# A change to a kernel

A Trainium2 kernel in raw Bass. Each change is traced through the code before it is run; then its result is given, and at the end why.

## The inputs

From the reference program:

~~~python
kernel_name = 'mk_decoder_postln_d1_seqx_r4_c4b664'
~~~

The reference program's inputs, by name, type and shape:

~~~text
x: float32 [4, 512, 512]
ctx_512: float32 [4, 512, 128]
L0_attn_time_decay: float32 [512]
L0_attn_time_first: float32 [512]
L0_attn_time_mix_key: float32 [1, 1, 512]
L0_attn_time_mix_value: float32 [1, 1, 512]
L0_attn_time_mix_receptance: float32 [1, 1, 512]
L0_attn_Wk: float32 [512, 512]
L0_attn_Wv: float32 [512, 512]
L0_attn_Wr: float32 [512, 512]
L0_attn_Wo: float32 [512, 512]
L0_xattn_Wq: float32 [128, 128]
L0_xattn_Wk: float32 [128, 128]
L0_xattn_gamma_raw: float32 []
L0_ffn_wq: float32 [512, 2048]
L0_ffn_bq: float32 [2048]
L0_ffn_wk: float32 [512, 2048]
L0_ffn_bk: float32 [2048]
L0_ffn_wv: float32 [512, 2048]
L0_ffn_bv: float32 [2048]
L0_ffn_wo: float32 [2048, 512]
L0_ffn_bo: float32 [512]
L0_ffn_ln1_w: float32 [512]
L0_ffn_ln1_b: float32 [512]
L0_ffn_ln2_w: float32 [512]
L0_ffn_ln2_b: float32 [512]
L0_ffn_w_gate: float32 [512, 4]
L0_ffn_we1: float32 [4, 512, 512]
L0_ffn_be1: float32 [4, 512]
L0_ffn_we2: float32 [4, 512, 512]
L0_ffn_be2: float32 [4, 512]
~~~

## The kernel

This version passes the check below. Parts that the changes do not touch are left out, as marked.

~~~python
from contextlib import ExitStack
import numpy as np
# ... lines 3 to 8 stand in the diff
P = 128
B, T, D = 4, 512, 512
C = D // P
TC = T // P
HEADS = 16
GH = 4
NG = HEADS // GH
E = 4
# ... lines 17 to 20 left out
RPG = ROUNDS // NG
KTH = (TOPK - 1) % 8
assert ROUNDS == RPG * NG
EPS = 1e-5
# ... lines 25 to 30 stand in the diff
                  ("ln1w", 4), ("ln1b", 4), ("ln2w", 4), ("ln2b", 4), ("be1", 16), ("gamma", 1)]:
    COL[_name] = _n
    _n += _w
NCOL = _n
def block_a(nc, dram, x1_d, sim_d):
    with ExitStack() as ctx:
        def sb(name, shape):
            return ctx.enter_context(nc.sbuf_tensor(name, shape, F32))
        def sem(name):
            return ctx.enter_context(nc.semaphore(name))
        W = sb("W", [P, 4, C, D])
# ... lines 42 to 45 left out
        xT = sb("xT", [P, C, T + 1])
        xr = sb("xr", [P, TC, D])
# ... lines 48 to 50 left out
        qk = sb("qkA", [P, 2, T])
# ... lines 52 to 69 left out
        z = sb("z", [P, TC, D])
        st = sb("stA", [P, TC, 6])
# ... lines 72 to 75 left out
        x1 = sb("x1A", [P, TC, D])
        ps = ctx.enter_context(nc.psum_tensor("psA", [P, 8, 512], F32))
        E1, E2S, E2, E1S = 0, 1, 2, 3
        Y = 6
# ... lines 80 to 97 left out
        s_y = sem("a_y")
# ... lines 99 to 106 left out
        def _(sp):
            sp.dma_start(xT[:, :, :], dram["xT"][0]).then_inc(s_xT, 16)
            sp.dma_start(vec[:, :], dram["vec"]).then_inc(s_const, 16)
            sp.dma_start(wqk[:, :, :], dram["wqkT"]).then_inc(s_const, 16)
            for i in range(4):
                sp.dma_start(W[:, i, :, :], dram["W"][i]).then_inc(s_const, 16)
            sp.sem_inc(s_x1o, 16)
            sp.sem_inc(s_simo, 16)
            with sp.Fori(0, B) as b:
                sp.wait_ge(s_mix, 12 * b + 18)
                sp.dma_start(xT[:, :, :], dram["xT"][(b + 1) % B]).then_inc(s_xT, 16)
                sp.wait_ge(s_sev, 6 * b + 6)
                sp.dma_start(sim_d[b], sim[:, :, :]).then_inc(s_simo, 16)
                sp.wait_ge(s_x1, b + 1)
                sp.dma_start(x1_d[b], x1[:, :, :]).then_inc(s_x1o, 16)
            sp.wait_ge(s_simo, 16 * B + 16)
            sp.wait_ge(s_x1o, 16 * B + 16)
            sp.wait_ge(s_xT, 16 * B + 16)
        @block.gpsimd
        def _(pool):
            nc.gpsimd.memset(mhalf[:, :], -0.5).then_inc(s_half, 1)
            pool.wait_ge(s_half, 1)
            pool.dma_start(cT[:, :], dram["cT"][0]).then_inc(s_cT, 16)
            pool.dma_start(xr[:, :, :], dram["x"][0]).then_inc(s_xr, 16)
            def ev_products(b, c):
# ... lines 132 to 134 left out
                nc.gpsimd.tensor_tensor(ev[:, i, :], ee[:, i, E2S, :], vs[:, i, :], ALU.mult).then_inc(s_ev, 1)
                nc.gpsimd.tensor_tensor(p2[:, i, :], ee[:, i, E2, :], vs[:, i, :], ALU.mult).then_inc(s_ev, 1)
            def sum_products(b, c):
                i = c % 2
                pool.wait_ge(s_scan, 4 * b + c + 1)
                nc.gpsimd.tensor_tensor(q1[:, i, :], ee[:, i, E1, :], Dn[:, i, 0:T], ALU.mult).then_inc(s_pq, 1)
                nc.gpsimd.tensor_tensor(p1[:, i, :], ee[:, i, E1, :], Nm[:, i, 0:T], ALU.mult).then_inc(s_pq, 1)
            with pool.Fori(0, B) as b:
# ... lines 143 to 148 left out
                pool.dma_start(cT[:, :], dram["cT"][(b + 1) % B]).then_inc(s_cT, 16)
# ... lines 150 to 152 left out
                pool.dma_start(xr[:, :, :], dram["x"][(b + 1) % B]).then_inc(s_xr, 16)
            pool.wait_ge(s_cT, 16 * B + 16)
            pool.wait_ge(s_xr, 16 * B + 16)
        @block.scalar
        def _(act):
# ... lines 158 to 160 left out
            act.sem_inc(s_vt, 2)
            def shift_parts(bm, c):
                act.wait_ge(s_mix, 12 * bm + 3 * c + 6)
                for m in range(3):
                    nc.scalar.mul(tmp[:, c % 2, m, :], xT[:, c, 0:T], omm[:, 4 * m + c:4 * m + c + 1]).then_inc(s_sh, 1)
            def chunk(b, c):
# ... lines 167 to 172 left out
                act.drain()
# ... lines 174 to 176 left out
                act.drain()
# ... lines 178 to 183 left out
            with act.Fori(0, B) as b:
# ... lines 185 to 187 left out
                for j in range(2):
                    act.wait_ge(s_sps, 6 * b + j + 1)
                    nc.scalar.copy(qk[:, j, :], ps[:, Y + j, :]).then_inc(s_sev, 1)
# ... lines 191 to 199 left out
        def _(dve):
# ... lines 201 to 205 left out
            v.tensor_scalar(omm[:, :], vec[:, 0:12], -1.0, 1.0, ALU.mult, ALU.add).then_inc(s_pre, 1)
            dve.wait_ge(s_pre, 5)
            v.tensor_scalar(td[:, :], td[:, :], -1.0, None, ALU.mult)
            dve.sem_inc(s_mix, 6)
            dve.sem_inc(s_dg, 2)
            dve.sem_inc(s_rw, 4)
            dve.sem_inc(s_z, 4)
            def mixes(bm):
                for c in range(C):
                    for m in range(3):
                        dve.wait_ge(s_sh, 12 * bm + 3 * c + m + 1)
                        v.scalar_tensor_tensor(mk[:, m, c, :], xT[:, c, 1:T + 1],
                                               vec[:, COL["mix"] + 4 * m + c:COL["mix"] + 4 * m + c + 1],
                                               tmp[:, c % 2, m, :], ALU.mult, ALU.add).then_inc(s_mix, 1)
            def exponents(b, c):
                k = ps[:, 3 * (c % 2), :]
                v.drain()
                dve.wait_ge(s_proj, 12 * b + 3 * c + 1)
                v.tensor_tensor_scan(Mx[:, 1:T + 1], td[:, c:c + 1].to_broadcast([P, T]), k, MX0, ALU.add, ALU.max)
                v.drain()
                v.scalar_tensor_tensor(dg[:, c % 2, 0, :], k, vec[:, COL["first"] + c:COL["first"] + c + 1],
                                       Mx[:, 0:T], ALU.add, ALU.subtract)
                v.scalar_tensor_tensor(dg[:, c % 2, 1, :], Mx[:, 0:T], td[:, c:c + 1], k, ALU.add,
                                       ALU.subtract).then_inc(s_dg, 1)
            def sums(b, c):
# ... lines 231 to 234 left out
                v.tensor_tensor_scan(Nm[:, i, 1:T + 1], ee[:, i, E1S, :], ev[:, i, :], 0.0, ALU.mult,
                                     ALU.add).then_inc(s_scan, 1)
            def outputs(b, c):
                i = c % 2
                v.drain()
# ... lines 240 to 242 left out
                v.drain()
                v.reciprocal(rec[:, :], den[:, :])
                v.scalar_tensor_tensor(num2[:, :], th[:, i, :], 1.0, num[:, :], ALU.add, ALU.mult)
                v.drain()
                v.scalar_tensor_tensor(rw[:, c, :], num2[:, :], 0.5, rec[:, :], ALU.mult,
                                       ALU.mult).then_inc(s_rw, 1)
            dve.wait_ge(s_xT, 16)
            mixes(0)
            with dve.Fori(0, B) as b:
# ... lines 252 to 263 left out
                v.drain()
                dve.wait_ge(s_xr, 16 * b + 16)
                for t in range(TC):
                    dve.wait_ge(s_y, 4 * b + t + 1)
                    v.tensor_tensor(z[:, t, :], ps[:, Y + t % 2, :], xr[:, t, :], ALU.add).then_inc(s_z, 1)
                    v.drain()
                    v.bn_stats(st[:, t, :], z[:, t, :])
                v.drain()
                for t in range(TC):
                    v.bn_aggr(mv[:, t, :], st[:, t, :])
                v.drain()
                v.tensor_scalar(var[:, :], mv[:, :, 1], EPS, None, ALU.add).then_inc(s_var, 1)
                dve.wait_ge(s_x1o, 16 * b + 16)
                dve.wait_ge(s_rstd, b + 1)
                for t in range(TC):
                    ins = v.tensor_scalar(x1[:, t, :], z[:, t, :], mv[:, t, 0:1], rstd[:, t:t + 1],
                                          ALU.subtract, ALU.mult)
                ins.then_inc(s_x1, 1)
        @block.tensor
        def _(pe):
            mm = nc.tensor.matmul
            pe.wait_ge(s_const, 96)
            def project(b, c):
# ... lines 287 to 290 left out
                for m in range(3):
                    for k in range(C):
                        ins = mm(ps[:, 3 * (c % 2) + m, :], W[:, m, k, c * P:(c + 1) * P], mk[:, m, k, :],
                                 start=(k == 0), stop=(k == C - 1))
                    ins.then_inc(s_proj, 1)
            with pe.Fori(0, B) as b:
# ... lines 297 to 299 left out
                for j in range(2):
                    pe.wait_ge(s_z, 4 * b + 3 + j)
                    mm(ps[:, Y + j, :], wqk[:, j, :], cT[:, :], start=True, stop=True).then_inc(s_sps, 1)
                pe.wait_ge(s_sev, 6 * b + 2)
                for t in range(TC):
                    if t >= 2:
                        pe.wait_ge(s_sev, 6 * b + t + 1)
                    mm(ps[:, Y + t % 2, :], qk[:, 0, t * P:(t + 1) * P], qk[:, 1, :], start=True,
# ... lines 308 to 312 left out
                for t in range(TC):
                    if t >= 2:
                        pe.wait_ge(s_z, 4 * b + t + 3)
                    for c in range(C):
                        ins = mm(ps[:, Y + t % 2, :], rw[:, c, t * P:(t + 1) * P], W[:, 3, c, :],
                                 start=(c == 0), stop=(c == C - 1))
# ... lines 319 to 326 stand in the diff
        ident = sb("ident", [P, P])
        rope = sb("rope", [P, 4, T])
        causal = sb("causal", [P, P])
        before = sb("before", [P, TC, E, E])
        bo = sb("bo", [P, D])
        wg = sb("wg", [P, C, E])
# ... lines 333 to 346 stand in the diff
        var = sb("var", [P, TC])
# ... lines 348 to 354 stand in the diff
        sx = Pr
        x1 = Vg
        nmax = sb("nmax", [P, TC])
        rsum = sb("rsum", [P, TC])
# ... lines 359 to 370 stand in the diff
        s_pre = sem("c_pre")
        s_half = sem("c_half")
        s_tkin = sem("c_tkin")
        s_tkdone = sem("c_tkdone")
# ... lines 375 to 377 left out
        s_xAT = sem("c_xAT")
        s_xATe = sem("c_xATe")
        s_var = sem("c_var")
        s_rstd = sem("c_rstd")
# ... lines 382 to 388 stand in the diff
        s_sh = sem("c_sh")
        s_rs = sem("c_rs")
        s_rope = sem("c_rope")
        s_S = sem("c_S")
        s_nm = sem("c_nm")
        s_P = sem("c_P")
        s_Pn = sem("c_Pn")
        s_T = sem("c_T")
        s_PT = sem("c_PT")
        s_PV = sem("c_PV")
# ... lines 399 to 405 stand in the diff
        s_comb = sem("c_comb")
        s_cT = sem("c_cT")
        s_cTe = sem("c_cTe")
        s_h1 = sem("c_h1")
        s_gel = sem("c_gel")
        s_y = sem("c_y")
        s_ye = sem("c_ye")
        s_fin = sem("c_fin")
        s_out = sem("c_out")
        block = ctx.enter_context(nc.Block())
        @block.sync
        def _(sp):
            sp.dma_start(tk[:, :, :], sim_d[0]).then_inc(s_tkin, 16)
            sp.dma_start(sx[:, :, :], sim_d[0]).then_inc(s_xin, 16)
            sp.dma_start(x1[:, :, :], x1_d[0]).then_inc(s_xin, 16)
            for dst, name in [(vec[:, :], "vec"), (ident[:, :], "ident"), (rope[:, :, :], "rope"),
# ... lines 422 to 472 stand in the diff
            act.wait_ge(s_const, 128)
# ... lines 474 to 484 stand in the diff
                bias = vec[:, bass.ds(COL["bq"] + 16 * a + n_head(hh), 1)]
                act.wait_ge(s_QK, 8 * G + 8 + 2 * hh + a + 1)
                act.wait_ge(s_rope, 2 * n + 1 + a)
                A(sh[0:64, a, :], ps[64:128, bank, :], ACT.Identity, bias=bias[64:128, :])
                A(sh[64:128, a, :], ps[0:64, bank, :], ACT.Identity, bias=bias[0:64, :]).then_inc(s_sh, 1)
            def exps(n):
                for t in range(TC):
                    act.wait_ge(s_nm, 4 * n + max(t, 1) + 1)
                    A(Pr[:, t, 0:(t + 1) * P], s_tile(t), ACT.Exp, bias=nmax[:, t:t + 1],
                      accum_out=rsum[:, t:t + 1]).then_inc(s_P, 1)
            def s_tile(t):
                return [ps[:, SA, 0:P], ps[:, SA, P:3 * P], ps[:, SB, 0:3 * P], ps[:, SC, 0:4 * P]][t]
            def pt_out(n):
                act.wait_ge(s_T, 3 * n + 1)
                nc.scalar.copy(PT[:, 0, :], ps[:, SA, :]).then_inc(s_PT, 1)
                act.wait_ge(s_T, 3 * n + 2)
                nc.scalar.copy(PT[:, 1, P:T], ps[:, SB, 0:3 * P])
                nc.scalar.copy(PT[:, 3, 3 * P:T], ps[:, SB, 3 * P:T]).then_inc(s_PT, 1)
# ... lines 503 to 520 stand in the diff
                with act.Fori(0, NG) as g:
                    G = b * NG + g
# ... lines 523 to 528 stand in the diff
                    for hh in range(GH):
                        n = 4 * G + hh
                        exps(n)
                        if hh == 0:
# ... lines 533 to 543 stand in the diff
                    A(lg[:, 2 + 2 * i, :, :], lg[:, 1 + 2 * i, :, :], ACT.Exp).then_inc(s_lgx, 1)
# ... lines 545 to 556 stand in the diff
            dve.wait_ge(s_const, 128)
            dve.wait_ge(s_pre, 1)
            v.tensor_scalar(gam[:, 0:1], gam[:, 2:3], 1.0, 0.125, ALU.add, ALU.mult)
            v.tensor_scalar(gam[:, 1:2], gam[:, 2:3], -0.5, 1.5, ALU.mult, ALU.add)
# ... lines 561 to 566 stand in the diff
                        v.max(m8[:, t, :], tk[:, t, :])
                    v.drain()
                    for t in tiles:
                        v.match_replace(tk[:, t, :], m8[:, t, :], tk[:, t, :], NEG)
                    v.drain()
            def layer_norm(k, src, dst):
                v.drain()
                for t in range(TC):
                    v.bn_stats(st[:, t, :], src[:, t, :])
                v.drain()
                for t in range(TC):
                    v.bn_aggr(mv[:, t, :], st[:, t, :])
                v.drain()
                v.tensor_scalar(var[:, :], mv[:, :, 1], EPS, None, ALU.add).then_inc(s_var, 1)
                dve.wait_ge(s_rstd, k)
                for t in range(TC):
                    ins = v.tensor_scalar(dst[:, t, :], src[:, t, :], mv[:, t, 0:1], rstd[:, t:t + 1],
                                          ALU.subtract, ALU.mult)
                return ins
            def s_tile(t):
                return [ps[:, SA, 0:P], ps[:, SA, P:3 * P], ps[:, SB, 0:3 * P], ps[:, SC, 0:4 * P]][t]
            def rotate(G, g, hh, a):
                n = 4 * G + hh
                bank = PJ + 2 * (hh % 2) + a
                dve.wait_ge(s_sh, 2 * n + a + 1)
                v.scalar_tensor_tensor(rc[:, a, :], ps[:, bank, :], vec[:, bass.ds(COL["bq"] + 16 * a + 4 * g + hh, 1)],
# ... lines 593 to 599 stand in the diff
                        dve.wait_ge(s_S, 4 * n + 2)
                    for t in (t0, t0 + 1):
                        if t0 == 2:
                            dve.wait_ge(s_S, 4 * n + t + 1)
                        diag = s_tile(t)[:, t * P:(t + 1) * P]
                        v.tensor_tensor(diag, diag, causal[:, :], ALU.add)
                    v.drain()
                    for t in (t0, t0 + 1):
                        v.tensor_reduce(nmax[:, t:t + 1], s_tile(t), AX.X, ALU.max, negate=True).then_inc(s_nm, 1)
            def normalise(n):
                for t0 in (0, 2):
                    dve.wait_ge(s_P, 4 * n + t0 + 2)
                    v.reciprocal(rinv[:, t0:t0 + 2], rsum[:, t0:t0 + 2])
                    v.drain()
                    for t in (t0, t0 + 1):
                        ins = v.tensor_scalar(Pr[:, t, 0:(t + 1) * P], Pr[:, t, 0:(t + 1) * P], rinv[:, t:t + 1],
                                              None, ALU.mult)
                ins.then_inc(s_Pn, 1)
            def threshold(k):
                v.drain()
                v.tensor_copy(thr[:, :], m8[:, :, KTH]).then_inc(s_tkdone, 1)
            def adjacency(k):
                for t in range(TC):
                    dve.wait_ge(s_xth, 4 * k + t + 1)
                    v.tensor_scalar(tx[:, t, :], tx[:, t, :], 1.0, None, ALU.add)
                v.drain()
                for t in range(TC):
                    v.scalar_tensor_tensor(sx[:, t, :], sx[:, t, :], thr[:, t:t + 1], tx[:, t, :], ALU.is_ge,
                                           ALU.mult).then_inc(s_xA, 1)
                v.drain()
            def symmetric(k):
                for t in range(TC):
                    dve.wait_ge(s_xAT, 4 * k + t + 1)
                    v.tensor_tensor(tx[:, t, :], ps[:, PJ + t, :], sx[:, t, :], ALU.add).then_inc(s_xATe, 1)
                v.drain()
                for t in range(TC):
                    v.tensor_scalar(tx[:, t, :], tx[:, t, :], gam[:, 0:1], None, ALU.mult)
                v.drain()
                for t in range(TC):
                    v.scalar_tensor_tensor(x2[:, t, :], x1[:, t, :], gam[:, 1:2], tx[:, t, :], ALU.mult, ALU.add)
            dve.wait_ge(s_tkin, 16)
            take_largest(range(TC), ROUNDS)
            threshold(0)
            adjacency(0)
# ... lines 644 to 649 stand in the diff
                with dve.Fori(0, NG) as g:
                    G = b * NG + g
                    dve.wait_ge(s_tkin, 16 * b + 32)
# ... lines 653 to 655 left out
                    for hh in range(GH):
# ... lines 657 to 662 left out
                            rotate(G, g, hh + 1, 1)
                        take_largest([hh], RPG - 2)
                    for t in range(TC):
# ... lines 666 to 671 stand in the diff
                def over(x):
                    return x.rearrange("p (t o) -> p t o", o=1).to_broadcast([P, TC, E])
                dve.wait_ge(s_lg, b + 1)
                v.tensor_copy(lg[:, 0, :, :], ps[:, SA, 0:TC * E].rearrange("p (t e) -> p t e", e=E))
                v.drain()
                v.tensor_reduce(r1[:, 0, :], lg[:, 0, :, :], AX.X, ALU.max)
                v.drain()
                v.tensor_tensor(lg[:, 1, :, :], lg[:, 0, :, :], over(r1[:, 0, :]), ALU.subtract).then_inc(s_lge, 1)
                dve.wait_ge(s_lgx, 2 * b + 1)
                v.tensor_reduce(r1[:, 1, :], lg[:, 2, :, :], AX.X, ALU.add)
                v.drain()
                v.reciprocal(r1[:, 2, :], r1[:, 1, :])
                v.drain()
                v.tensor_tensor(lg[:, 0, :, :], lg[:, 2, :, :], over(r1[:, 2, :]), ALU.mult)
                v.drain()
                v.tensor_reduce(r1[:, 3, :], lg[:, 0, :, :], AX.X, ALU.max)
                for j in range(E):
                    pj = lg[:, 0, :, j:j + 1].to_broadcast([P, TC, E])
                    v.tensor_tensor(cmp_[:, 0, :, :, j], pj, lg[:, 0, :, :], ALU.is_gt)
                    v.tensor_tensor(cmp_[:, 1, :, :, j], pj, lg[:, 0, :, :], ALU.is_equal)
                v.drain()
                v.tensor_tensor(cmp_[:, 2, :, :, :], cmp_[:, 1, :, :, :], before[:, :, :, :], ALU.mult)
                v.tensor_tensor(lg[:, 3, :, :], lg[:, 0, :, :], over(r1[:, 3, :]), ALU.subtract).then_inc(s_lge, 1)
                v.drain()
                v.tensor_tensor(cmp_[:, 1, :, :, :], cmp_[:, 0, :, :, :], cmp_[:, 2, :, :, :], ALU.add)
                v.drain()
                v.tensor_reduce(lg[:, 5, :, :], cmp_[:, 1, :, :, :], AX.X, ALU.add)
                v.drain()
                dve.wait_ge(s_lgx, 2 * b + 2)
                v.scalar_tensor_tensor(lg[:, 1, :, :], lg[:, 5, :, :], 2.0, lg[:, 4, :, :], ALU.is_lt, ALU.mult)
                v.drain()
                v.tensor_reduce(r1[:, 4, :], lg[:, 1, :, :], AX.X, ALU.add)
                v.drain()
                v.reciprocal(r1[:, 5, :], r1[:, 4, :])
                v.drain()
                v.tensor_tensor(lg[:, 5, :, :], lg[:, 1, :, :], over(r1[:, 5, :]), ALU.mult).then_inc(s_comb, 1)
                def add_expert(e):
                    for t in range(TC):
                        v.drain()
# ... lines 711 to 726 stand in the diff
                for t in range(TC):
                    v.tensor_tensor(h[:, t, :], x2[:, t, :], bo[:, :], ALU.add)
        @block.tensor
        def _(pe):
            mm = nc.tensor.matmul
            tr = nc.tensor.transpose
            pe.wait_ge(s_const, 128)
            pe.sem_inc(s_QK, 8)
            pe.sem_inc(s_V, 4)
# ... lines 736 to 748 stand in the diff
                        pe.wait_ge(s_Oe, 4 * G + 2 * hh + a + 1)
# ... lines 750 to 773 stand in the diff
                    ins = tr(ps[:, SA, t * P:(t + 1) * P], Pr[:, t, 0:P], ident[:, :])
                ins.then_inc(s_T, 1)
                for t in range(1, TC):
                    tr(ps[:, SB, (t - 1) * P:t * P], Pr[:, t, P:2 * P], ident[:, :])
                tr(ps[:, SB, 3 * P:T], Pr[:, 3, 3 * P:T], ident[:, :]).then_inc(s_T, 1)
                for t in range(2, TC):
                    ins = tr(ps[:, SC, (t - 2) * P:(t - 1) * P], Pr[:, t, 2 * P:3 * P], ident[:, :])
                ins.then_inc(s_T, 1)
            def weigh_values(G, n, hh):
                if hh == 0:
                    pe.wait_ge(s_Ve, 4 * G + 4)
                pe.wait_ge(s_OT, n + 1)
                for i, j in enumerate((0, 1, 3, 2)):
                    pe.wait_ge(s_PT, 3 * n + (1, 2, 2, 3)[i])
                    ins = mm(ps[:, PV, j * P:T], Vg[:, j, hh * P:(hh + 1) * P], PT[:, j, j * P:T], start=(i == 0),
                             stop=(i == 3), skip_group_check=True)
                ins.then_inc(s_PV, 1)
            def project_out(G, heads):
# ... lines 792 to 800 stand in the diff
                pe.wait_ge(s_xA, 4 * k + 4)
                for t in range(TC):
                    for m in range(TC):
                        ins = tr(ps[:, PJ + t, m * P:(m + 1) * P], sx[:, m, t * P:(t + 1) * P], ident[:, :])
                    ins.then_inc(s_xAT, 1)
            transposed_adjacency(0)
            transposed(0, 0)
# ... lines 808 to 857 stand in the diff
                    ins = tr(ps[0:E, SB, t * P:(t + 1) * P], lg[:, 5, t, :], ident[:, :])
                ins.then_inc(s_cT, 1)
                pe.wait_ge(s_cTe, b + 1)
                for t in range(TC):
                    mm(ps[:, SA + t, :], combT[:, t * P:(t + 1) * P], be2[:, :], start=True, stop=True).then_inc(s_y, 1)
                pe.wait_ge(s_gel, 16 * b + 8)
                transposed_adjacency(b + 1)
                expert_out(0)
                for e in range(1, E):
                    expert_in(e)
                    if e == E - 1:
                        pe.wait_ge(s_gel, 16 * b + 20)
                        transposed(b + 1, 0)
                    expert_out(e)
def decoder(nc, dram, out):
    x1_d = nc.dram_tensor("x1_scratch", (B, P, TC, D), F32, kind="Internal").ap()
    sim_d = nc.dram_tensor("sim_scratch", (B, P, TC, T), F32, kind="Internal").ap()
    block_a(nc, dram, x1_d, sim_d)
    block_c(nc, dram, x1_d, sim_d, out)
def rope_tables():
    f = np.float32
    inv = f(1.0) / np.power(f(10000.0), np.arange(0, P, 2, dtype=f) / f(P)).astype(f)
    ang = (np.arange(T, dtype=f)[:, None] * inv[None, :]).astype(f)
    ang = np.concatenate([ang, ang], 1).T
    cos, sin = np.cos(ang).astype(f), np.sin(ang).astype(f)
    sin[:P // 2] *= -1
    s = f(P ** -0.5)
    return np.ascontiguousarray(np.stack([cos * s, sin * s, cos, sin], 1))
def kernel(**inputs):
    from concourse import bacc
    from concourse.bass_utils import run_bass_kernel_spmd
    a = {k: np.asarray(v) for k, v in inputs.items()}
    def rows(w):
        return w.reshape(-1, P, w.shape[-1]).transpose(1, 0, 2)
    def feat(w):
        return w.reshape(-1, P).T
    def tokens(x):
        return x.reshape(B, TC, P, -1).transpose(0, 2, 1, 3)
    f = "L0_ffn_"
    r = "L0_attn_"
    vec = np.concatenate(
        [feat(a[r + "time_mix_" + n]) for n in ("key", "value", "receptance")]
        + [feat(a[r + "time_decay"]), feat(a[r + "time_first"])]
        + [feat(a[f + n]) for n in ("bq", "bk", "bv", "ln1_w", "ln1_b", "ln2_w", "ln2_b", "be1")]
# ... lines 902 to 907 stand in the diff
        "vec": vec,
        "wqkT": np.stack([a["L0_xattn_Wq"].T, a["L0_xattn_Wk"].T], 1),
        "W": np.stack([rows(a[r + n]) for n in ("Wk", "Wv", "Wr", "Wo")]),
        "x": tokens(a["x"]),
        "xT": np.pad(xT, ((0, 0), (0, 0), (0, 0), (1, 0))),
        "cT": a["ctx_512"].transpose(0, 2, 1),
        "ident": np.eye(P, dtype=np.float32),
        "rope": rope_tables(),
        "causal": np.where(q[None, :] > q[:, None], np.float32(NEG), np.float32(0)),
        "before": before,
# ... lines 918 to 929 stand in the diff
    dram = {k: nc.dram_tensor("in_" + k, w.shape, mybir.dt.from_np(w.dtype), kind="ExternalInput").ap()
            for k, w in arrays.items()}
    out = nc.dram_tensor("out_x", (B, P, TC, D), F32, kind="ExternalOutput").ap()
    decoder(nc, dram, out)
    res = run_bass_kernel_spmd(nc, [{"in_" + k: w for k, w in arrays.items()}], core_ids=[0])
    y = res.results[0]["out_x"]
    return y.transpose(0, 2, 1, 3).reshape(B, T, D)
~~~

## The check

Each version is built for the chip and then run in the instruction-level simulator with its race detector on. The run must end, and the outputs must be finite and agree with the reference within bounds. A version can fail by a data race, a semaphore race, a deadlock, NaN or inf, wrong values, a read of memory that it has not written, or a refusal by the build. The simulator fills memory that was never written with NaN and refuses most reads of bytes that still belong to an earlier tile.

## Change 1, to the kernel above

~~~diff
--- before.py
+++ after.py
@@ -3,6 +3,7 @@
 import concourse.bass as bass
 from concourse import mybir
 F32 = mybir.dt.float32
+F32R = mybir.dt.float32r
 ALU = mybir.AluOpType
 ACT = mybir.ActivationFunctionType
 AX = mybir.AxisListType
@@ -25,6 +26,9 @@
 SIM_SCALE = float(1.0 / (np.sqrt(np.float32(DM // XHEADS)) * XHEADS))
 NEG = -1e30
 MX0 = -1e38
+SETS = NG + E // 2
+MATS = 4 * SETS
+SLOTS = (2, 0, 1, 3)
 COL = {}
 _n = 0
 for _name, _w in [("mix", 12), ("decay", 4), ("first", 4), ("bq", 16), ("bk", 16), ("bv", 16),
@@ -319,8 +323,8 @@
                     ins.then_inc(s_y, 1)
 def block_c(nc, dram, x1_d, sim_d, out):
     with ExitStack() as ctx:
-        def sb(name, shape):
-            return ctx.enter_context(nc.sbuf_tensor(name, shape, F32))
+        def sb(name, shape, dt=F32):
+            return ctx.enter_context(nc.sbuf_tensor(name, shape, dt))
         def sem(name):
             return ctx.enter_context(nc.semaphore(name))
         vec = sb("vec", [P, NCOL])
@@ -333,14 +337,19 @@
         be2 = sb("be2", [E, D])
         gam = sb("gam", [P, 4])
         mhalf = sb("mhalf", [P, TC])
-        wa = sb("wa", [P, 4, C, GH * P])
-        we = sb("we", [P, 2, C, D])
+        ws = sb("ws", [P, 2, C * D])
+        wh = sb("wh", [P, 4, C, D], F32R)
+        wl = sb("wl", [P, 4, C, D], F32R)
+        wgh = sb("wgh", [P, C, E], F32R)
+        wgl = sb("wgl", [P, C, E], F32R)
         tk = sb("tk", [P, TC, T])
         m8 = sb("m8", [P, TC, 8])
         thr = sb("thr", [P, TC])
         x2 = sb("x2", [P, TC, D])
         xn = sb("xn", [P, TC, D])
-        xT = sb("xnT", [P, C, T])
+        xf = sb("xf", [P, 2, T])
+        xh = sb("xh", [P, C, T], F32R)
+        xl = sb("xl", [P, C, T], F32R)
         h = sb("h", [P, TC, D])
         st = sb("st", [P, TC, 6])
         mv = sb("mv", [P, TC, 2])
@@ -348,7 +357,6 @@
         rstd = sb("rstd", [P, TC])
         sh = sb("sh", [P, 2, T])
         rc = sb("rc", [P, 2, T])
-        rs_ = sb("rs_", [P, 2, T])
         qk = sb("qk", [P, 2, 2, T])
         Vg = sb("Vg", [P, TC, GH * P])
         Pr = sb("Pr", [P, TC, T])
@@ -359,12 +367,13 @@
         rinv = sb("rinv", [P, TC])
         PT = sb("PT", [P, TC, T])
         tx = PT
-        OT = sb("OT", [P, GH, T])
-        hm = sb("hm", [P, 2, C, T])
+        of = sb("of", [P, 2, T])
+        oh = sb("oh", [P, GH, T], F32R)
+        ol = sb("ol", [P, GH, T], F32R)
         lg = sb("lg", [P, 6, TC, E])
         r1 = sb("r1", [P, 6, TC])
         cmp_ = sb("cmp", [P, 3, TC, E, E])
-        combT = sb("combT", [E, T])
+        combT = rc[0:E, 0, :]
         ps = ctx.enter_context(nc.psum_tensor("ps", [P, 8, 512], F32))
         PJ, SA, SB, SC, PV = 0, 4, 5, 6, 7
         s_const = sem("c_const")
@@ -382,7 +391,13 @@
         s_xn = sem("c_xn")
         s_nT = sem("c_nT")
         s_nTe = sem("c_nTe")
-        s_w = [sem(f"c_w{i}") for i in range(4)]
+        s_ws = [sem(f"c_ws{i}") for i in range(2)]
+        s_wh = sem("c_wh")
+        s_split = sem("c_split")
+        s_xs = sem("c_xs")
+        s_Oh = sem("c_Oh")
+        s_Os = sem("c_Os")
+        s_hs = sem("c_hs")
         s_QK = sem("c_QK")
         s_V = sem("c_V")
         s_Ve = sem("c_Ve")
@@ -399,7 +414,6 @@
         s_OT = sem("c_OT")
         s_O = sem("c_O")
         s_Oe = sem("c_Oe")
-        s_we = [sem(f"c_we{i}") for i in range(2)]
         s_lg = sem("c_lg")
         s_lge = sem("c_lge")
         s_lgx = sem("c_lgx")
@@ -422,51 +436,84 @@
                               (causal[:, :], "causal"), (before[:, :, :, :], "before"), (bo[:, :], "bo"),
                               (wg[:, :, :], "wg"), (be2[:, :], "be2")]:
                 sp.dma_start(dst, dram[name]).then_inc(s_const, 16)
-            sp.sem_inc(s_out, 16)
+            def load(b, st, i):
+                sp.wait_ge(s_split, MATS * b + 4 * st + i + 1)
+                sp.dma_start(ws[:, i % 2, :], dram["wset"][st, i]).then_inc(s_ws[i % 2], 16)
+            sp.wait_ge(s_tkdone, 1)
+            sp.dma_start(tk[:, :, :], sim_d[1]).then_inc(s_tkin, 16)
             with sp.Fori(0, B) as b:
-                sp.wait_ge(s_tkdone, b + 1)
-                sp.dma_start(tk[:, :, :], sim_d[(b + 1) % B]).then_inc(s_tkin, 16)
                 with sp.Fori(0, NG) as g:
-                    G = b * NG + g
-                    sp.wait_ge(s_QK, 8 * G + 8)
-                    sp.dma_start(wa[:, 0, :, :], dram["wq"][g]).then_inc(s_w[0], 16)
-                    sp.dma_start(wa[:, 1, :, :], dram["wk"][g]).then_inc(s_w[1], 16)
-                    sp.wait_ge(s_O, 4 * G + 4)
-                    sp.dma_start(wa[:, 3, :, :], dram["wo"][g]).then_inc(s_w[3], 16)
+                    for i in range(4):
+                        load(b, g, i)
+                for i in range(4):
+                    load(b, NG, i)
                 sp.wait_ge(s_PV, 16 * b + 16)
                 sp.dma_start(sx[:, :, :], sim_d[(b + 1) % B]).then_inc(s_xin, 16)
                 sp.dma_start(x1[:, :, :], x1_d[(b + 1) % B]).then_inc(s_xin, 16)
-                for e in range(E):
-                    sp.wait_ge(s_h1, 16 * b + 4 * e + 4)
-                    sp.dma_start(we[:, 0, :, :], dram["we1"][e]).then_inc(s_we[0], 16)
-                    sp.wait_ge(s_y, 20 * b + 4 * e + (8 if e else 4))
-                    sp.dma_start(we[:, 1, :, :], dram["we2"][e]).then_inc(s_we[1], 16)
-                sp.wait_ge(s_fin, b + 1)
-                sp.dma_start(out[b], tx[:, :, :]).then_inc(s_out, 16)
-            sp.wait_ge(s_out, 16 * B + 16)
+                sp.wait_ge(s_tkdone, b + 2)
+                sp.dma_start(tk[:, :, :], sim_d[(b + 2) % B]).then_inc(s_tkin, 16)
+                for i in range(4):
+                    load(b, NG + 1, i)
+            for i in range(4):
+                load(B, 0, i)
+            sp.wait_ge(s_tkin, 16 * B + 32)
         @block.gpsimd
         def _(pool):
             nc.gpsimd.memset(mhalf[:, :], -0.5).then_inc(s_half, 1)
             pool.wait_ge(s_half, 1)
             pool.wait_ge(s_const, 128)
+            pool.sem_inc(s_split, 2)
+            pool.sem_inc(s_Os, 2)
             def root(n):
                 pool.wait_ge(s_var, n)
                 nc.gpsimd.tensor_tensor(rstd[:, :], var[:, :], mhalf[:, :], ALU.pow).then_inc(s_rstd, 1)
             def sines(n, a):
                 pool.wait_ge(s_sh, 2 * n + a + 1)
-                nc.gpsimd.tensor_tensor(rs_[:, a, :], sh[:, a, :], rope[:, 2 * a + 1, :], ALU.mult).then_inc(s_rs, 1)
+                nc.gpsimd.tensor_tensor(sh[:, a, :], sh[:, a, :], rope[:, 2 * a + 1, :], ALU.mult).then_inc(s_rs, 1)
+            def weight_lo(K, i):
+                pool.wait_ge(s_wh, K + 1)
+                nc.gpsimd.tensor_tensor(wl[:, SLOTS[i], :, :].rearrange("p c n -> p (c n)"), ws[:, i % 2, :],
+                                        wh[:, SLOTS[i], :, :].rearrange("p c n -> p (c n)"),
+                                        ALU.subtract).then_inc(s_split, 1)
+            def head_lo(n, hh):
+                pool.wait_ge(s_Oh, n + 1)
+                nc.gpsimd.tensor_tensor(ol[:, hh, :], of[:, hh % 2, :], oh[:, hh, :], ALU.subtract).then_inc(s_Os, 1)
+            for i in range(4):
+                weight_lo(i, i)
             root(1)
             root(2)
             with pool.Fori(0, B) as b:
                 with pool.Fori(0, NG) as g:
                     G = b * NG + g
-                    pool.wait_ge(s_V, 4 * G + 4)
-                    pool.dma_start(wa[:, 2, :, :], dram["wv"][g]).then_inc(s_w[2], 16)
-                    for hh in range(GH):
+                    K = MATS * b + 4 * g + 4
+                    def both_sines(hh):
                         sines(4 * G + hh, 0)
                         sines(4 * G + hh, 1)
-                for i in range(4):
-                    root(4 * b + i + 3)
+                    both_sines(0)
+                    both_sines(1)
+                    head_lo(4 * G, 0)
+                    weight_lo(K, 0)
+                    both_sines(2)
+                    head_lo(4 * G + 1, 1)
+                    both_sines(3)
+                    head_lo(4 * G + 2, 2)
+                    weight_lo(K + 1, 1)
+                    weight_lo(K + 2, 2)
+                    head_lo(4 * G + 3, 3)
+                    weight_lo(K + 3, 3)
+                K = MATS * b + 4 * NG + 4
+                root(4 * b + 3)
+                weight_lo(K, 0)
+                weight_lo(K + 1, 1)
+                weight_lo(K + 2, 2)
+                root(4 * b + 4)
+                weight_lo(K + 3, 3)
+                weight_lo(K + 4, 0)
+                root(4 * b + 5)
+                weight_lo(K + 5, 1)
+                weight_lo(K + 6, 2)
+                root(4 * b + 6)
+                weight_lo(K + 7, 3)
         @block.scalar
         def _(act):
             A = nc.scalar.activation
@@ -474,11 +521,14 @@
             A(gam[:, 2:3], vec[:, COL["gamma"]:COL["gamma"] + 1], ACT.Tanh, scale=0.5).then_inc(s_pre, 1)
             act.sem_inc(s_OT, 1)
             act.sem_inc(s_gel, 4)
+            act.sem_inc(s_out, 16)
             def col(name, i):
                 return vec[:, COL[name] + i:COL[name] + i + 1]
-            def swap_halves(n, head, a):
-                bank = ps[:, PJ + {0: 0, 1: 2, 2: 0, 3: 2}[n % 4 if isinstance(n, int) else 0], :]
-                return bank
+            def weight_hi(K, i):
+                act.wait_ge(s_ws[i % 2], 16 * K_half(K, i) + 16)
+                nc.scalar.copy(wh[:, SLOTS[i], :, :].rearrange("p c n -> p (c n)"), ws[:, i % 2, :]).then_inc(s_wh, 1)
+            def K_half(K, i):
+                return K + i // 2
             def swapped(G, hh, a):
                 n = 4 * G + hh
                 bank = PJ + 2 * (hh % 2) + a
@@ -503,18 +553,25 @@
                 act.wait_ge(s_T, 3 * n + 3)
                 nc.scalar.copy(PT[:, 2, 2 * P:T], ps[:, SC, 0:2 * P]).then_inc(s_PT, 1)
             def ot_out(n, g, hh):
+                act.wait_ge(s_Os, n + 1)
                 act.wait_ge(s_PV, n + 1)
-                A(OT[:, hh, :], ps[:, PV, :], ACT.Identity,
+                A(of[:, hh % 2, :], ps[:, PV, :], ACT.Identity,
                   bias=vec[:, bass.ds(COL["bv"] + 4 * g + hh, 1)]).then_inc(s_OT, 1)
+                act.drain()
+                nc.scalar.copy(oh[:, hh, :], of[:, hh % 2, :]).then_inc(s_Oh, 1)
             def normed(b, which, lnw, lnb):
                 for c in range(C):
+                    if c >= 2:
+                        act.wait_ge(s_xs, 8 * b + 4 * which + c - 1)
                     act.wait_ge(s_nT, 8 * b + 4 * which + c + 1)
-                    A(xT[:, c, :], ps[:, PJ + c, :], ACT.Identity, bias=col(lnb, c),
+                    A(xf[:, c % 2, :], ps[:, PJ + c, :], ACT.Identity, bias=col(lnb, c),
                       scale=col(lnw, c)).then_inc(s_nTe, 1)
             def half_tanh(k):
                 act.wait_ge(s_xin, 32 * k + 32)
                 for t in range(TC):
                     A(tx[:, t, :], sx[:, t, :], ACT.Tanh, scale=0.5).then_inc(s_xth, 1)
+            for i in range(4):
+                weight_hi(0, i)
             half_tanh(0)
             normed(0, 0, "ln1w", "ln1b")
             with act.Fori(0, B) as b:
@@ -523,6 +580,7 @@
                     def n_head(hh):
                         return 4 * g + hh
                     act.wait_ge(s_out, 16 * b + 16)
+                    K2 = MATS // 2 * b + 2 * g + 2
                     for hh in range(2):
                         swapped(G, hh, 0)
                         swapped(G, hh, 1)
@@ -533,11 +591,17 @@
                             for t in range(TC):
                                 act.wait_ge(s_V, 4 * G + 4 + t + 1)
                                 nc.scalar.copy(Vg[:, t, :], ps[:, PJ + t, :]).then_inc(s_Ve, 1)
+                            weight_hi(K2, 0)
                         if 1 <= hh < 3:
                             swapped(G, hh + 1, 0)
                             swapped(G, hh + 1, 1)
                         pt_out(n)
                         ot_out(n, g, hh)
+                        if hh == 2:
+                            weight_hi(K2, 1)
+                            weight_hi(K2, 2)
+                    act.wait_ge(s_O, 4 * G + 8)
+                    weight_hi(K2, 3)
                 normed(b, 1, "ln2w", "ln2b")
                 for i in range(2):
                     act.wait_ge(s_lge, 2 * b + i + 1)
@@ -545,12 +609,21 @@
                 half_tanh(b + 1)
                 act.wait_ge(s_cT, b + 1)
                 nc.scalar.copy(combT[:, :], ps[0:E, SB, :]).then_inc(s_cTe, 1)
+                K2 = MATS // 2 * b + 2 * NG + 2
                 for e in range(E):
                     for i in range(C):
+                        act.wait_ge(s_hs, 16 * b + 4 * e + i + 3)
                         act.wait_ge(s_h1, 16 * b + 4 * e + i + 5)
-                        A(hm[:, e % 2, i, :], ps[:, PJ + i, :], ACT.Gelu,
+                        A(of[:, i % 2, :], ps[:, PJ + i, :], ACT.Gelu,
                           bias=col("be1", 4 * e + i)).then_inc(s_gel, 1)
-                normed(b + 1, 0, "ln1w", "ln1b")
+                    if e == E - 1:
+                        normed(b + 1, 0, "ln1w", "ln1b")
+                    weight_hi(K2 + 2 * (e // 2), 2 * (e % 2))
+                    act.wait_ge(s_y, 20 * b + 4 * e + 12)
+                    weight_hi(K2 + 2 * (e // 2), 2 * (e % 2) + 1)
+                act.wait_ge(s_fin, b + 1)
+                act.dma_start(out[b], tx[:, :, :]).then_inc(s_out, 16)
+            act.wait_ge(s_out, 16 * B + 16)
         @block.vector
         def _(dve):
             v = nc.vector
@@ -561,6 +634,22 @@
             dve.sem_inc(s_rope, 2)
             dve.sem_inc(s_Oe, 4)
             dve.sem_inc(s_ye, 4)
+            dve.sem_inc(s_hs, 4)
+            v.tensor_copy(wgh[:, :, :], wg[:, :, :])
+            v.drain()
+            v.tensor_tensor(wgl[:, :, :], wg[:, :, :], wgh[:, :, :], ALU.subtract)
+            def split_normed(k, which):
+                for c in range(C):
+                    dve.wait_ge(s_nTe, 8 * k + 4 * which + c + 1)
+                    v.tensor_copy(xh[:, c, :], xf[:, c % 2, :])
+                    v.drain()
+                    v.tensor_tensor(xl[:, c, :], xf[:, c % 2, :], xh[:, c, :], ALU.subtract).then_inc(s_xs, 1)
+            def split_hidden(b, e):
+                for i in range(C):
+                    dve.wait_ge(s_gel, 16 * b + 4 * e + i + 5)
+                    v.tensor_copy(oh[:, i, :], of[:, i % 2, :])
+                    v.drain()
+                    v.tensor_tensor(ol[:, i, :], of[:, i % 2, :], oh[:, i, :], ALU.subtract).then_inc(s_hs, 1)
             def take_largest(tiles, rounds):
                 for _ in range(rounds):
                     for t in tiles:
@@ -593,7 +682,7 @@
                                        rope[:, 2 * a, :], ALU.add, ALU.mult)
                 v.drain()
                 dve.wait_ge(s_rs, 2 * n + a + 1)
-                v.tensor_tensor(qk[:, hh % 2, a, :], rc[:, a, :], rs_[:, a, :], ALU.add).then_inc(s_rope, 1)
+                v.tensor_tensor(qk[:, hh % 2, a, :], rc[:, a, :], sh[:, a, :], ALU.add).then_inc(s_rope, 1)
             def maxima(n):
                 for t0 in (0, 2):
                     if t0 == 0:
@@ -644,6 +733,7 @@
             symmetric(0)
             layer_norm(1, x2, x2)
             layer_norm(2, x2, xn).then_inc(s_xn, 1)
+            split_normed(0, 0)
             for t in range(TC):
                 v.tensor_tensor(h[:, t, :], x2[:, t, :], bo[:, :], ALU.add)
             with dve.Fori(0, B) as b:
@@ -666,6 +756,7 @@
                         dve.wait_ge(s_O, 4 * G + t + 5)
                         v.tensor_tensor(h[:, t, :], ps[:, PJ + t, :], h[:, t, :], ALU.add).then_inc(s_Oe, 1)
                 layer_norm(4 * b + 3, h, xn).then_inc(s_xn, 1)
+                split_normed(b, 1)
                 for t in range(TC):
                     v.tensor_tensor(h[:, t, :], x2[:, t, :], h[:, t, :], ALU.add)
                 threshold(b + 1)
@@ -711,16 +802,21 @@
                         dve.wait_ge(s_y, 20 * b + 4 * e + t + 9)
                         v.scalar_tensor_tensor(h[:, t, :], ps[:, SA + t, :], lg[:, 5, t, e:e + 1], h[:, t, :],
                                                ALU.mult, ALU.add).then_inc(s_ye, 1)
+                adjacency(b + 1)
                 for t in range(TC):
                     dve.wait_ge(s_y, 20 * b + t + 5)
                     v.tensor_tensor(h[:, t, :], ps[:, SA + t, :], h[:, t, :], ALU.add).then_inc(s_ye, 1)
-                adjacency(b + 1)
+                split_hidden(b, 0)
                 symmetric(b + 1)
                 add_expert(0)
+                split_hidden(b, 1)
                 layer_norm(4 * b + 4, x2, x2)
                 add_expert(1)
+                split_hidden(b, 2)
                 layer_norm(4 * b + 5, x2, xn).then_inc(s_xn, 1)
                 add_expert(2)
+                split_hidden(b, 3)
+                split_normed(b + 1, 0)
                 add_expert(3)
                 layer_norm(4 * b + 6, h, tx).then_inc(s_fin, 1)
                 v.drain()
@@ -736,13 +832,22 @@
             pe.sem_inc(s_O, 4)
             pe.sem_inc(s_h1, 4)
             pe.sem_inc(s_y, 4)
+            def product(dst, terms, first=True, last=True):
+                for j, (ah, al, bh, bl) in enumerate(terms):
+                    start, stop = first and j == 0, last and j == len(terms) - 1
+                    mm(dst, ah, bh, start=start, stop=False, skip_group_check=True)
+                    mm(dst, ah, bl, start=False, stop=False, skip_group_check=True)
+                    ins = mm(dst, al, bh, start=False, stop=stop, skip_group_check=True)
+                return ins
+            def ready(K):
+                pe.wait_ge(s_split, K + 3)
             def transposed(b, which):
                 pe.wait_ge(s_xn, 2 * b + which + 1)
                 for c in range(C):
                     for t in range(TC):
                         ins = tr(ps[:, PJ + c, t * P:(t + 1) * P], xn[:, t, c * P:(c + 1) * P], ident[:, :])
                     ins.then_inc(s_nT, 1)
-            def project_qk(G, hh):
+            def project_qk(G, K, hh):
                 for a in range(2):
                     bank = PJ + 2 * (hh % 2) + a
                     if hh < 2:
@@ -750,24 +855,21 @@
                     else:
                         pe.wait_ge(s_Ve, 4 * G + 2 * (hh - 2) + a + 1)
                     if hh == 0:
-                        pe.wait_ge(s_w[a], 16 * G + 16)
-                    for k in range(C):
-                        ins = mm(ps[:, bank, :], wa[:, a, k, hh * P:(hh + 1) * P], xT[:, k, :], start=(k == 0),
-                                 stop=(k == C - 1))
-                    ins.then_inc(s_QK, 1)
+                        ready(K + 1 + a)
+                    cols = slice(hh * P, (hh + 1) * P)
+                    product(ps[:, bank, :], [(wh[:, a, k, cols], wl[:, a, k, cols], xh[:, k, :], xl[:, k, :])
+                                             for k in range(C)]).then_inc(s_QK, 1)
             def scores(n, hh):
                 pe.wait_ge(s_rope, 2 * n + 4)
                 q, k = qk[:, hh % 2, 0, :], qk[:, hh % 2, 1, :]
                 for t, dst in enumerate([ps[:, SA, 0:P], ps[:, SA, P:3 * P], ps[:, SB, 0:3 * P], ps[:, SC, 0:4 * P]]):
                     mm(dst, q[:, t * P:(t + 1) * P], k[:, 0:(t + 1) * P], start=True, stop=True).then_inc(s_S, 1)
             def values(G):
-                pe.wait_ge(s_w[2], 16 * G + 16)
                 for t in range(TC):
                     pe.wait_ge(s_rope, 8 * G + t + 3)
-                    for k in range(C):
-                        ins = mm(ps[:, PJ + t, :], xT[:, k, t * P:(t + 1) * P], wa[:, 2, k, :], start=(k == 0),
-                                 stop=(k == C - 1))
-                    ins.then_inc(s_V, 1)
+                    rows = slice(t * P, (t + 1) * P)
+                    product(ps[:, PJ + t, :], [(xh[:, k, rows], xl[:, k, rows], wh[:, 2, k, :], wl[:, 2, k, :])
+                                               for k in range(C)]).then_inc(s_V, 1)
             def transpose_probs(n):
                 pe.wait_ge(s_Pn, n + 1)
                 for t in range(TC):
@@ -792,9 +894,10 @@
                 for t in range(TC):
                     if heads[0] == 0:
                         pe.wait_ge(s_rope, 8 * G + t + 7)
-                    for hh in heads:
-                        ins = mm(ps[:, PJ + t, :], OT[:, hh, t * P:(t + 1) * P], wa[:, 3, hh, :], start=(hh == 0),
-                                 stop=(hh == GH - 1), skip_group_check=True)
+                    rows = slice(t * P, (t + 1) * P)
+                    ins = product(ps[:, PJ + t, :], [(oh[:, hh, rows], ol[:, hh, rows], wh[:, 3, hh, :],
+                                                      wl[:, 3, hh, :]) for hh in heads],
+                                  first=heads[0] == 0, last=heads[-1] == GH - 1)
                     if heads[-1] == GH - 1:
                         ins.then_inc(s_O, 1)
             def transposed_adjacency(k):
@@ -808,50 +911,52 @@
             with pe.Fori(0, B) as b:
                 with pe.Fori(0, NG) as g:
                     G = b * NG + g
-                    pe.wait_ge(s_nTe, 8 * b + 4)
-                    project_qk(G, 0)
-                    project_qk(G, 1)
+                    K = MATS * b + 4 * g
+                    pe.wait_ge(s_xs, 8 * b + 4)
+                    project_qk(G, K, 0)
+                    project_qk(G, K, 1)
                     for hh in range(GH):
                         n = 4 * G + hh
                         scores(n, hh)
                         if hh == 0:
                             values(G)
                         elif hh < 3:
-                            project_qk(G, hh + 1)
+                            project_qk(G, K, hh + 1)
                         else:
-                            pe.wait_ge(s_w[3], 16 * G + 16)
-                            pe.wait_ge(s_OT, n + 1)
+                            ready(K + 3)
+                            pe.wait_ge(s_Os, n + 2)
                             project_out(G, range(3))
                         transpose_probs(n)
                         weigh_values(G, n, hh)
-                    pe.wait_ge(s_OT, 4 * G + 5)
+                    pe.wait_ge(s_Os, 4 * G + 6)
                     project_out(G, [3])
                 transposed(b, 1)
-                pe.wait_ge(s_nTe, 8 * b + 8)
-                for t in range(TC):
-                    for k in range(C):
-                        ins = mm(ps[:, SA, t * E:(t + 1) * E], xT[:, k, t * P:(t + 1) * P], wg[:, k, :],
-                                 start=(k == 0), stop=(k == C - 1))
+                pe.wait_ge(s_xs, 8 * b + 8)
+                for t in range(TC):
+                    rows = slice(t * P, (t + 1) * P)
+                    ins = product(ps[:, SA, t * E:(t + 1) * E], [(xh[:, k, rows], xl[:, k, rows], wgh[:, k, :],
+                                                                  wgl[:, k, :]) for k in range(C)])
                 ins.then_inc(s_lg, 1)
+                KE = MATS * b + 4 * NG
                 def expert_in(e):
-                    pe.wait_ge(s_we[0], 64 * b + 16 * e + 16)
+                    ready(KE + 2 * e)
+                    slot = (2, 1)[e % 2]
                     for i in range(C):
                         pe.wait_ge(s_gel, 16 * b + 4 * e + i + 1)
                         if e == 1:
                             pe.wait_ge(s_xATe, 4 * b + i + 5)
-                        for k in range(C):
-                            ins = mm(ps[:, PJ + i, :], we[:, 0, k, i * P:(i + 1) * P], xT[:, k, :], start=(k == 0),
-                                     stop=(k == C - 1))
-                        ins.then_inc(s_h1, 1)
+                        cols = slice(i * P, (i + 1) * P)
+                        product(ps[:, PJ + i, :], [(wh[:, slot, k, cols], wl[:, slot, k, cols], xh[:, k, :],
+                                                    xl[:, k, :]) for k in range(C)]).then_inc(s_h1, 1)
                 def expert_out(e):
-                    pe.wait_ge(s_we[1], 64 * b + 16 * e + 16)
-                    pe.wait_ge(s_gel, 16 * b + 4 * e + 8)
+                    ready(KE + 2 * e + 1)
+                    slot = (0, 3)[e % 2]
+                    pe.wait_ge(s_hs, 16 * b + 4 * e + 8)
                     for t in range(TC):
                         pe.wait_ge(s_ye, 20 * b + 4 * e + t + 5)
-                        for i in range(C):
-                            ins = mm(ps[:, SA + t, :], hm[:, e % 2, i, t * P:(t + 1) * P], we[:, 1, i, :],
-                                     start=(i == 0), stop=(i == C - 1))
-                        ins.then_inc(s_y, 1)
+                        rows = slice(t * P, (t + 1) * P)
+                        product(ps[:, SA + t, :], [(oh[:, i, rows], ol[:, i, rows], wh[:, slot, i, :],
+                                                    wl[:, slot, i, :]) for i in range(C)]).then_inc(s_y, 1)
                 expert_in(0)
                 pe.wait_ge(s_comb, b + 1)
                 for t in range(TC):
@@ -902,6 +1007,10 @@
         + [np.broadcast_to(a["L0_xattn_gamma_raw"].reshape(1, 1), (P, 1))], axis=1)
     xT = a["x"].reshape(B, T, C, P).transpose(0, 3, 2, 1)
     groups = (C, P, NG, GH * P)
+    by_group = np.stack([a[f + n].reshape(groups).transpose(2, 1, 0, 3) for n in ("wv", "wq", "wk")]
+                        + [a[f + "wo"].reshape(NG, GH, P, D).transpose(0, 2, 1, 3)], 1)
+    by_expert = np.stack([w.reshape(E, C, P, D).transpose(0, 2, 1, 3) for w in (a[f + "we1"], a[f + "we2"])], 1)
+    by_expert = by_expert.reshape(E // 2, 4, P, C, D)
     before = np.broadcast_to((np.arange(E)[None, :] < np.arange(E)[:, None]).astype(np.float32), (P, TC, E, E))
     q = np.arange(P)
     arrays = {
@@ -918,12 +1027,7 @@
         "bo": np.broadcast_to(a[f + "bo"], (P, D)),
         "wg": rows(a[f + "w_gate"]),
         "be2": a[f + "be2"],
-        "wq": a[f + "wq"].reshape(groups).transpose(2, 1, 0, 3),
-        "wk": a[f + "wk"].reshape(groups).transpose(2, 1, 0, 3),
-        "wv": a[f + "wv"].reshape(groups).transpose(2, 1, 0, 3),
-        "wo": a[f + "wo"].reshape(NG, GH, P, D).transpose(0, 2, 1, 3),
-        "we1": np.stack([rows(w) for w in a[f + "we1"]]),
-        "we2": np.stack([rows(w) for w in a[f + "we2"]]),
+        "wset": np.concatenate([by_group, by_expert]).reshape(SETS, 4, P, C * D),
     }
     arrays = {k: np.ascontiguousarray(w) for k, w in arrays.items()}
     nc = bacc.Bacc("TRN2", target_bir_lowering=False, num_devices=1)
~~~

### Trace

**Step 1. Hunks, in order.**
- Constants: `F32R`; SETS = 4 + 2 = 6, MATS = 24, `SLOTS = (2, 0, 1, 3)`.
- Tiles: `wa`, `we`, `xT`, `rs_`, `OT`, `hm` go. `ws`, `wh`, `wl`, `wgh`, `wgl`, `xf`, `xh`, `xl`, `of`, `oh`, `ol` come. `combT` becomes `rc[0:E, 0, :]`.
- Semaphores: `s_ws[2]`, `s_wh`, `s_split`, `s_xs`, `s_Oh`, `s_Os`, `s_hs` replace `s_w`, `s_we`.
- sync: one weight stream through `ws`; the `tk` reload moves; the output store goes to scalar.
- gpsimd: low parts, in-place sines, roots interleaved.
- scalar: `weight_hi`, `of`/`oh` writes, gelu into `of`, output DMA.
- vector: `split_normed`, `split_hidden`, earlier `adjacency`.
- tensor: `product` with three matmuls per term.
- Host: `wset`.

**Step 2. Does SBUF hold it?** In KiB per partition: ws 16, wh 32, wl 32, tk 8, x2 8, xn 8, xf 4, xh 8, xl 8, h 8, sh 4, rc 4, qk 8, Vg 8, Pr 8, PT 8, of 4, oh 8, ol 8, rope 8, ident and causal 1, bo 2, be2 2. That is 205 KiB = 209920 bytes. Small tiles: vec 404, before 256, wg/wgh/wgl 192, cmp 768, lg 384, r1 96, m8 128, st 96, mv 32, and eight 16-byte tiles 128, giving 2484. The total is 212404 bytes. The Trainium skill's SBUF page gives 224 − 16, about 208 KiB usable. There are about 400 bytes spare; rounding small tiles to 32 bytes costs about 150. It fits, narrowly.

**Step 3. Host layout against slots.** `by_group` is (4,4,P,4,512) in order wv, wq, wk, wo. SLOTS sends these to 2, 0, 1, 3, which `project_qk` (slot a), `values` (2) and `project_out` (3) read. `by_expert` sets hold we1[0], we2[0], we1[1], we2[1] in slots 2, 0, 1, 3, matching `(2, 1)[e % 2]` and `(0, 3)[e % 2]`. Shapes and names agree.

**Step 4. Weight staging counts.** Load s waits `s_split >= s+1`; with the initial 2 this means `weight_lo` s−2 is done, the previous user of that `ws` half. Only one DMA per `s_ws` is in flight, so its count cannot be met by another. `weight_hi` waits 16·(2·set + i//2) + 16: set 0, i=3 gives 32; b=1, g=0 prefetch K2 = 14, i=0 gives 240, the fifteenth load, set 7, i=0. `ready(K)` waits K+3 = 2 + (K+1). At the end `load(B, 0, i)` supplies set 24, used by the last `weight_hi(K2 + 2, ...)`.

**Step 5. Is a slot overwritten while the matmuls read it?** Slot 2 is rewritten after all `s_V` waits. Slots 0 and 1 are rewritten at hh=2 after `ot_out`, whose `s_PV` follows the head-3 projections on PE. Slot 3 follows `act.wait_ge(s_O, 4 * G + 8)`: 4 initial plus all groups through G. For experts, slot 2 follows all gelus of e=0, and slot 0 follows `s_y` 20b+12. e=1 frees slots 1 and 3 at 20b+16, e=2 frees slot 0 at 20b+20, e=3 frees slot 3 at 20b+24. `wl` is written behind `s_wh`, so it inherits each order. `values` lost its own wait, but `ready(K+1)` in `project_qk` covers index K.

**Step 6. `xf`, `xh`, `xl`.** `normed` with c=2 waits 8b+4·which+1, so `split_normed` c=0 is finished. For c<2 the older reader is covered by PE's `s_xs` wait before the next `s_nT`. `xh` is overwritten for b+1 only after `s_nTe`, from `transposed(b+1, 0)`, queued behind `expert_in(3)`. The PE page says matmuls complete in program order, which closes the overwrite.

**Step 7. `of`, `oh`, `ol`.** `ot_out` waits `s_Os >= n+1`, i.e. head n−2 with initial 2. `project_out(range(3))` waits n+2 at n=4G+3, head 4G+2; the last waits 4G+6, head 4G+3. Gelu q=16b+4e+i waits q+3, which is split q−2. `hm` had two halves and `oh` has one: can `split_hidden(b, 1)` overwrite what `expert_out(0)` reads? `add_expert(0)` before it waits `s_y` up to 20b+12, after all four tiles of expert 0. The same holds for e=2 and 3. Act's own copy from `of` follows `act.drain()`.

**Step 8. `sh` in place and `combT` in `rc`.** `swapped` waits `s_rope` 2n+1+a, which says head n−1 is combined, so `sh` is free. The vector engine reads `sh` only after `s_rs`. `combT` is written after `s_cT`, past all rotations, and read by PE before `s_y`; the next rotation comes after the vector engine waited for it.

**Step 9. Deadlock in the group loop?** Pool puts `head_lo(4G, 0)` before `both_sines(2)`. It needs `ot_out(0)`, which needs head 0's probabilities, not head 2's rotation. Heads 2 and 3 follow suit, with act's `swapped(hh + 1)` after the earlier `ot_out`. The vector order at source lines 657 to 662 is left out; the visible part places the next head's rotation inside the hh loop.

**Step 10. Deadlock in the expert phase?** Gelu (0,2) needs `split_hidden(b, 0)`, which now precedes `symmetric`, while PE waits `s_gel` 16b+8 before `transposed_adjacency`. `adjacency` ahead needs only `s_xth`, issued earlier by act. Pool's root(4b+4) follows index 24b+22, needing act past gelu e=1, enabled by `split_hidden(b, 1)` ahead of that norm. root(4b+5) follows index 24b+24, after gelu e=2, likewise enabled. root(4b+6) follows index 24b+26, after `normed(b+1, 0)`, fed by `split_normed(b+1, 0)` ahead of `add_expert(3)`. sync's `s_tkdone` b+2 comes from `threshold(b + 1)`, after root(4b+3), which pool runs before waiting for index 24b+20. No cycle appears.

**Step 11. `tk` and output.** `tk` loads total 2+4, so 96 = 16B+32; iteration b waits 16b+32, and each reload follows `threshold`. The output DMA sits behind `s_fin`; the next `tx` write by `pt_out` follows `s_out` 16b+16, and the end waits 80.

**Step 12. Operands and numbers.** Every float32r matmul operand is produced by an instruction writing a float32r tile; both sides of each product match. High·high + high·low + low·high drops only low·low. The start flag falls on the first matmul per bank group; `project_out([3])` starts none and accumulates on its own bank. The gate's four column groups share bank SA but run one after another, so clearing bits harms no open sum. The Trainium skill does not say how many bits float32r keeps.

**Step 13. Weighing.** No fault follows from the lines. The riskiest new access is `split_hidden(b, 1)` writing single-buffered `oh`, closed by `dve.wait_ge(s_y, 20 * b + 4 * e + t + 9)` in `add_expert(0)`. Residual doubt lies in the narrow space margin and float32r rules. The forecast is that it will pass.

Verdict before the run: it passes the check (chance of passing: 79 in 100).

### Result

The version passed the check.

## Why change 1 passed

A near version deadlocked:

~~~text
DeadlockException: Deadlock detected!
simulate(): machine quiescent with 28 timeline(s) still parked — deadlock:
  core 0 I-1431: parked on SemWait { wait: SyncWait { sync_type: semaphore, id: 140, ant_name: Some("c_ws0"), wait_mode: sem_ge_reg, wait_value: None, wait_reg: Some("Activation_tmp_1428") }, receive_overhead_ns: 8 }
  core 0 I-2321: parked on SemWait { wait: SyncWait { sync_type: semaphore, id: 156, ant_name: Some("c_P"), wait_mode: sem_ge_reg, wait_value: None, wait_reg: Some("DVE_tmp_2293") }, receive_overhead_ns: 7 }
[cut]
~~~

From that version to this one:

~~~diff
--- before.py
+++ after.py
@@ -446,6 +446,6 @@
                     for i in range(4):
                         load(b, g, i)
-                load(b, NG, 0)
-                load(b, NG, 1)
+                for i in range(4):
+                    load(b, NG, i)
                 sp.wait_ge(s_PV, 16 * b + 16)
                 sp.dma_start(sx[:, :, :], sim_d[(b + 1) % B]).then_inc(s_xin, 16)
@@ -453,8 +453,8 @@
                 sp.wait_ge(s_tkdone, b + 2)
                 sp.dma_start(tk[:, :, :], sim_d[(b + 2) % B]).then_inc(s_tkin, 16)
-                load(b, NG, 2)
-                load(b, NG, 3)
                 for i in range(4):
                     load(b, NG + 1, i)
+            for i in range(4):
+                load(B, 0, i)
             sp.wait_ge(s_tkin, 16 * B + 32)
         @block.gpsimd
~~~

The place that could most easily break is sync's weight stream against scalar's prefetch. In group g=3 scalar runs `weight_hi(K2, 1)` and `weight_hi(K2, 2)` at hh=2, before head 3's `exps`. For b=0, K2=8, so i=2 waits for `s_ws[0]` at 16·9+16 = 160, the tenth load of that half.

Here `for i in range(4): load(b, NG, i)` stands before `sp.wait_ge(s_PV, 16 * b + 16)`, so the load is issued.

The near version issued only `load(b, NG, 0)` and `load(b, NG, 1)` there, leaving `c_ws0` at 144. Loads 2 and 3 stood behind `s_PV` 16b+16, which needs head 3's exponentials, queued behind the parked scalar copy: a cycle. The message shows Activation parked on `c_ws0` and DVE on `c_P`, which is `normalise` lacking those exponentials. The iteration is likely b=0; the register values are not printed.

The other added lines, `load(B, 0, i)`, close a second hang: the last iteration's `weight_hi` asks for set 24, while the loop loads sets 0 to 23. That fault alone was not run. The deciding rule comes from the code: each engine's waits stand in program order, and a load must not wait on work its consumer blocks.

On a chip. No chip run of this version is shown, and a pass in the simulator leaves that open.

The trace in hindsight. The forecast was right. Step 4 traced the stream's counts and rightly closed the tail with `load(B, 0, i)`. The main cycle was not examined: step 9 tested the group loop for pool and scalar but never set sync's `s_PV` wait against `weight_hi(K2, 2)`.

Step 5 is false in one place: "e=1 frees slots 1 and 3 at 20b+16". Slot 1 is rewritten by index 2, before that wait; what frees it is the gelu wait on `s_h1`, reaching 16b+12. Only slot 3 follows 20b+16.

Step 9 rested partly on left-out lines, and said so. The result settles the narrow space margin and the build's acceptance of the float32r operands left open in step 13.

To carry over. When a DMA queue feeds a prefetching engine through a few staging slots, check that each load the engine waits for is issued before any queue wait on work that engine does later, and that the last prefetch has a load.
